# A change to a kernel

A Trainium2 kernel in Tile. Each change is traced through the code before it is run; then its result is given, and at the end why.

## The inputs

From the reference program:

~~~python
kernel_name = 'mk_decoder_postln_d1_seqx_r4_ea8e71'
~~~

The reference program's inputs, by name, type and shape:

~~~text
x: float32 [32, 256, 256]
ctx_1024: float32 [32, 256, 256]
mask_Bx1x1xS2_ik0: int32 [32, 1, 1, 256]
L0_attn_wq: float32 [256, 256]
L0_attn_wk: float32 [256, 256]
L0_attn_wv: float32 [256, 256]
L0_xattn_Wq: float32 [256, 256]
L0_xattn_bq: float32 [256]
L0_xattn_Wk: float32 [256, 256]
L0_xattn_bk: float32 [256]
L0_xattn_Wv: float32 [256, 256]
L0_xattn_bv: float32 [256]
L0_xattn_Wo: float32 [256, 256]
L0_xattn_bo: float32 [256]
L0_ffn_router_w: float32 [256, 8]
L0_ffn_router_b: float32 [8]
L0_ffn_w1: float32 [8, 256, 1024]
L0_ffn_b1: float32 [8, 1024]
L0_ffn_w2: float32 [8, 1024, 256]
L0_ffn_b2: float32 [8, 256]
~~~

## The kernel

This version passes the check below.

~~~python
from contextlib import ExitStack
import heapq
import numpy as np
import concourse.bass as bass
import concourse.tile as tile
from concourse import mybir
from concourse.masks import make_identity
F32 = mybir.dt.float32
F16 = mybir.dt.float16
I32 = mybir.dt.int32
U32 = mybir.dt.uint32
AF = mybir.ActivationFunctionType
ALU = mybir.AluOpType
AX = mybir.AxisListType
PSUM = bass.MemoryType.PSUM
DRAM = bass.MemoryType.DRAM
MANUAL = {mybir.EngineType.PE}
WS = 64.0
MS = 256.0
MSC = 64.0
EPS = 1e-5
MASKC = (61024.0, 61024.0, 22.3125)
QC = 32768.0
E = 8
D = 256
HID = 1024
NH = 16
ROW = 272
BIGID = 1 << 20
class Timeline:
    def __init__(self):
        self.heap, self.n = [], 0
    def add(self, time, gen):
        heapq.heappush(self.heap, (time, self.n, gen))
        self.n += 1
    def run(self):
        while self.heap:
            time, _, gen = heapq.heappop(self.heap)
            try:
                self.add(time + next(gen), gen)
            except StopIteration:
                pass
def decoder(tc, t, NB, CAP):
    nc = tc.nc
    ctx = ExitStack()
    NTOK = NB * 256
    ST = CAP // 128
    dram = ctx.enter_context(tc.tile_pool(name="dram", bufs=1, space=DRAM))
    const = ctx.enter_context(tc.tile_pool(name="const", bufs=1))
    buf = dram.tile([E * CAP, ROW], F32, name="buf")
    yb = dram.tile([NTOK, D], F32, name="yb")
    ident = const.tile([128, 128], F32, name="ident")
    make_identity(nc, ident)
    cst = const.tile([128, 128], F16, name="utri")
    nc.sync.dma_start(out=cst, in_=t["utri"])
    ones16 = const.tile([128, 128], F16, name="ones16")
    nc.vector.memset(ones16, 1.0)
    ropeC = const.tile([128, 2, 16], F32, name="ropeC")
    nc.sync.dma_start(out=ropeC, in_=t["ropec"])
    ropeS = const.tile([128, 2, 16], F32, name="ropeS")
    nc.sync.dma_start(out=ropeS, in_=t["ropes"])
    iota8 = const.tile([128, 8], F32, name="iota8")
    nc.sync.dma_start(out=iota8, in_=t["iota8"].partition_broadcast(128))
    ioslot = const.tile([128, 8], F32, name="ioslot")
    nc.vector.tensor_scalar(ioslot, iota8, float(CAP), None, ALU.mult)
    iotok = const.tile([128, 2], F32, name="iotok")
    nc.sync.dma_start(out=iotok, in_=t["iotok"])
    mhalf = const.tile([128, 2], F32, name="mhalf")
    nc.gpsimd.memset(mhalf, -0.5)
    cmask = const.tile([128, NH, 3], F32, name="cmask")
    for i, v in enumerate(MASKC):
        nc.gpsimd.memset(cmask[:, :, i], v)
    zrow = const.tile([128, ROW], F32, name="zrow")
    nc.gpsimd.memset(zrow, 0.0)
    nc.gpsimd.memset(zrow[:, 264:265].bitcast(I32), BIGID)
    for e in range(E):
        nc.scalar.dma_start(
            out=buf[e * CAP:(e + 1) * CAP, :].rearrange("(a p) c -> p a c", p=128),
            in_=zrow.unsqueeze(1).to_broadcast([128, ST, ROW]),
        )
    att = ExitStack()
    selfp = att.enter_context(tc.tile_pool(name="selfp", bufs=1))
    inp = att.enter_context(tc.tile_pool(name="inp", bufs=2))
    wp = att.enter_context(tc.tile_pool(name="attw", bufs=1))
    whi = wp.tile([128, 2, 1792], F16, name="whi")
    wlo = wp.tile([128, 2, 1792], F16, name="wlo")
    with tc.tile_pool(name="wst", bufs=1) as wst:
        for a, b in ((0, 512), (512, 768), (768, 1280), (1280, 1792)):
            wf = wst.tile([128, 2, b - a], F32, name=f"wf{a}")
            nc.sync.dma_start(out=wf, in_=t["wall"][:, :, a:b])
            nc.scalar.activation(whi[:, :, a:b], wf, AF.Copy, scale=WS)
            nc.vector.scalar_tensor_tensor(
                wlo[:, :, a:b], wf, WS, whi[:, :, a:b], ALU.mult, ALU.subtract)
    WQK, WV, WCQ, WCKV, WCO = (0, 512), (512, 768), (768, 1024), (1024, 1536), (1536, 1792)
    rw_hi = wp.tile([128, 2, 8], F16, name="rw_hi")
    rw_lo = wp.tile([128, 2, 8], F16, name="rw_lo")
    rwf = wp.tile([128, 2, 8], F32, name="rwf")
    nc.sync.dma_start(out=rwf, in_=t["rw"])
    nc.scalar.activation(rw_hi, rwf, AF.Copy, scale=MS)
    nc.vector.scalar_tensor_tensor(rw_lo, rwf, MS, rw_hi, ALU.mult, ALU.subtract)
    biases = wp.tile([128, 1024], F32, name="biases")
    nc.scalar.dma_start(out=biases, in_=t["bias"].partition_broadcast(128))
    bq, bk, bv, bo = (biases[:, i * 256:(i + 1) * 256] for i in range(4))
    rb = wp.tile([128, 8], F32, name="rb")
    nc.scalar.dma_start(out=rb, in_=t["rb"].partition_broadcast(128))
    mki = wp.tile([128, 2, NB], I32, name="mki")
    nc.sync.dma_start(out=mki, in_=t["mask"])
    mkf = wp.tile([128, 2, NB], F32, name="mkf")
    nc.vector.tensor_scalar(mkf, mki, 0, None, ALU.not_equal)
    mk16 = wp.tile([128, 2, NB], F16, name="mk16")
    nc.vector.tensor_copy(mk16, mkf)
    anyv = wp.tile([128, NB], F32, name="anyv")
    anys = wp.tile([128, NB], F32, name="anys")
    mka = wp.tile([128, 2, NB], F32, name="mka")
    with tc.tile_pool(name="pmask", bufs=1, space=PSUM) as pmk:
        cnt = pmk.tile([128, NB], F32, name="cnt")
        for j in range(2):
            nc.tensor.matmul(cnt, ones16, mk16[:, j, :], start=j == 0, stop=j == 1)
        nc.vector.tensor_scalar(anyv, cnt, 1.0, None, ALU.min)
    nc.vector.tensor_scalar(anys, anyv, 1.0 / WS, None, ALU.mult)
    nc.vector.tensor_tensor(mka, mkf, anyv.unsqueeze(1).to_broadcast([128, 2, NB]), ALU.subtract)
    qn, kn, vag = {}, {}, {}
    for kind, pool in (("s", selfp), ("c", wp)):
        for s in range(2):
            q = pool.tile([128, 2, 2, 8, 64], F16, name=f"qn_{kind}{s}")
            qf = q.rearrange("p a t h d -> p (a t h) d")
            nc.vector.memset(qf[:, :, 48:64], 0.0)
            nc.vector.memset(qf[:, :, 48:51], QC)
            qn[kind, s] = q
            v = pool.tile([128, 2, NH, 32], F32, name=f"vag_{kind}{s}")
            nc.gpsimd.memset(v[:, :, :, 16:32], 1.0)
            vag[kind, s] = v
        k = pool.tile([128, 2, NH, 64], F16, name=f"kn_{kind}")
        nc.vector.memset(k[:, :, :, 48:64], 0.0)
        nc.vector.memset(k[:, :, :, 51:53], MSC)
        kn[kind] = k
    NRACC = 3
    racc = [wp.tile([128, 8], F16, name=f"racc{i}") for i in range(NRACC)]
    nc.vector.memset(racc[0], 0.0)
    stk = att.enter_context(tc.tile_pool(name="stk", bufs=2))
    one = att.enter_context(tc.tile_pool(name="one", bufs=1))
    ptp = att.enter_context(tc.tile_pool(name="ptp", bufs=8))
    wrk = att.enter_context(tc.tile_pool(name="wrk", bufs=2))
    sml = att.enter_context(tc.tile_pool(name="sml", bufs=4))
    pS = att.enter_context(tc.tile_pool(name="pS", bufs=2, space=PSUM))
    pT = att.enter_context(tc.tile_pool(name="pT", bufs=2, space=PSUM))
    pA = att.enter_context(tc.tile_pool(name="pA", bufs=1, space=PSUM))
    pM = att.enter_context(tc.tile_pool(name="pM", bufs=1, space=PSUM))
    state = {}
    flat = lambda a: a.rearrange("p h d -> p (h d)")
    tok = lambda tt: slice(tt * 128, tt * 128 + 128)
    def dep(a, b):
        tc.add_manual_dep(
            a.ins, b.ins.name, mybir.DependencyInfo(
                mybir.DependencyClass.NoSync, mybir.DependencyReason.DATA), reason="order")
    def proj(ps, hi, lo, cols):
        a, b = cols
        k = 0
        for c in range(2):
            for st, w in ((hi(c), whi), (hi(c), wlo), (lo(c), whi)):
                nc.tensor.matmul(ps, st, w[:, c, a:b], start=k == 0, stop=k == 5)
                k += 1
    def load_split(src, tag):
        f = inp.tile([128, 2, 256], F32, name=f"{tag}f")
        nc.sync.dma_start(out=f, in_=src)
        h = inp.tile([128, 2, 256], F16, name=f"{tag}h")
        nc.scalar.copy(h, f)
        l = inp.tile([128, 2, 256], F16, name=f"{tag}l")
        nc.gpsimd.tensor_tensor(l, f, h, ALU.subtract)
        return h, l
    def put(dst, slots, r):
        v = dst[:, :, :, 0:48].rearrange("p a h (s d) -> p a h s d", d=16)
        his, lo = slots
        nc.scalar.copy(
            v[:, :, :, his, :],
            r.rearrange("p (a h o d) -> p a h o d", a=2, o=1, d=16).to_broadcast([128, 2, 8, 2, 16]))
        nc.gpsimd.tensor_tensor(
            v[:, :, :, lo, :], r.rearrange("p (a h d) -> p a h d", a=2, d=16), v[:, :, :, 0, :],
            ALU.subtract)
    def put_q(q, tt, r):
        put(q[:, :, tt], (slice(0, 2), 2), r)
    def put_k(k, tt, r):
        put(k[:, tt].rearrange("p (a h) d -> p a h d", a=2), (slice(0, 3, 2), 1), r)
    def tr_q(dst, q):
        nc.sync.dma_start_transpose(
            out=dst.rearrange("p a t j k -> p (a t j) k"), in_=q.rearrange("p a t h d -> p (a t h d)"))
    def tr_k(dst, k):
        nc.sync.dma_start_transpose(
            out=dst.rearrange("p t j k -> p (t j) k"), in_=k.rearrange("p t h d -> p (t h d)"))
    def stacks(kind, b):
        state["st", kind, b] = (
            stk.tile([128, 2, 8, 128], F16, name=f"k_{kind}"),
            stk.tile([128, 2, 2, 4, 128], F16, name=f"q_{kind}"),
            one.tile([128, 2, 2, 4, 128], F16, name=f"qm_{kind}"))
        return state["st", kind, b]
    def self_prep(b):
        h, l = load_split(t["xT"][:, b], "xs")
        xn = wrk.tile([128, 2, 256], F32, name="xn")
        nc.sync.dma_start(out=xn, in_=t["xn"][b])
        state["x", b] = xn
        ks, qs, _ = stacks("s", b)
        v, q, k = vag["s", b % 2], qn["s", b % 2], kn["s"]
        yield PREP[0]
        for tt in range(2):
            ts = tok(tt)
            ps = pM.tile([128, 512], F32, name="pm")
            proj(ps, lambda c: h[:, c, ts], lambda c: l[:, c, ts], WQK)
            p3 = ps.rearrange("p (h d) -> p h d", d=16)
            cb = ropeC[:, tt, :].unsqueeze(1).to_broadcast([128, 32, 16])
            sb = ropeS[:, tt, :].unsqueeze(1).to_broadcast([128, 32, 16])
            t1 = wrk.tile([128, 512], F32, name="t1")
            t2 = wrk.tile([128, 512], F32, name="t2")
            nc.vector.tensor_tensor(t1.rearrange("p (h d) -> p h d", d=16), p3, cb, ALU.mult)
            nc.vector.tensor_tensor(t2.rearrange("p (h d) -> p h d", d=16), p3, sb, ALU.mult)
            r = wrk.tile([128, 512], F32, name="r")
            two = lambda a: a.rearrange("p (a w) -> p a w", w=2)
            nc.gpsimd.tensor_tensor(two(r), two(t1), two(t2)[:, :, ::-1], ALU.add)
            put_q(q, tt, r[:, 0:256])
            put_k(k, tt, r[:, 256:512])
            if tt == 1:
                tr_q(qs, q)
                tr_k(ks, k)
            yield PREP[1 + tt]
        for tt in range(2):
            ts = tok(tt)
            pv = pM.tile([128, 512], F32, name="pm")
            proj(pv[:, 0:256], lambda c: h[:, c, ts], lambda c: l[:, c, ts], WV)
            nc.scalar.activation(
                v[:, tt, :, 0:16], pv[:, 0:256].rearrange("p (h d) -> p h d", d=16),
                AF.Copy, scale=1.0 / WS)
            yield PREP[3 + tt]
    def cross_kv(b):
        h, l = load_split(t["cT"][:, b], "xc")
        ks, _, _ = stacks("c", b)
        v, k = vag["c", b % 2], kn["c"]
        yield KV[0]
        for tt in range(2):
            ts = tok(tt)
            ps = pM.tile([128, 512], F32, name="pm")
            proj(ps, lambda c: h[:, c, ts], lambda c: l[:, c, ts], WCKV)
            r = wrk.tile([128, 256], F32, name="rk")
            nc.vector.scalar_tensor_tensor(r, ps[:, 0:256], 1.0 / WS, bk, ALU.mult, ALU.add)
            nc.vector.scalar_tensor_tensor(
                v[:, tt, :, 0:16], ps[:, 256:512].rearrange("p (h d) -> p h d", d=16), 1.0 / WS,
                bv.rearrange("p (h d) -> p h d", d=16), ALU.mult, ALU.add)
            nc.gpsimd.tensor_scalar(k[:, tt, :, 48:51], cmask, mka[:, tt, b:b + 1], None, ALU.mult)
            put_k(k, tt, r)
            if tt == 1:
                tr_k(ks, k)
            yield KV[1]
    def smax(kind, b):
        ks, qs, qm = state["st", kind, b]
        q = qn[kind, b % 2]
        mx = sml.tile([128, 2, NH], F32, name="mx")
        for J in range(4):
            for tt in range(2):
                ts = tok(tt)
                ps = pS.tile([128, 2, 2, 256], F32, name="ps")
                for j in range(2):
                    for p in range(2):
                        rows = slice(64 * p, 64 * p + 51)
                        nc.tensor.matmul(
                            ps[:, p, j, :], qs[rows, J // 2, tt, 2 * (J % 2) + j, :],
                            ks[rows, :, 2 * J + j, :],
                            start=True, stop=True)
                nc.vector.tensor_reduce(
                    mx[:, tt, 4 * J:4 * J + 4].rearrange("p (j w) -> p w j", w=2), ps, AX.X, ALU.max)
                yield SSTEP
            if J % 2 == 1:
                a = J // 2
                mh = mx[:, :, 8 * a:8 * a + 8]
                hi = q[:, a, :, :, 51]
                nc.vector.tensor_scalar(hi, mh, -1.0 / MSC, None, ALU.mult)
                nc.vector.scalar_tensor_tensor(
                    q[:, a, :, :, 52], mh, -1.0 / MSC, hi, ALU.mult, ALU.subtract)
                nc.sync.dma_start_transpose(
                    out=qm[:, a].rearrange("p t j k -> p (t j) k"),
                    in_=q[:, a].rearrange("p t h d -> p (t h d)"))
    def expav(kind, b):
        ks, _, qm = state["st", kind, b]
        v = vag[kind, b % 2]
        oT = one.tile([128, 4, 256], F32, name=f"oT_{kind}")
        state["oT", kind, b] = oT
        pts = {}
        pav = None
        def av(g, kk):
            nonlocal pav
            if g % 2 == 0 and kk == 0:
                pav = pA.tile([128, 2, 256], F32, name="pav")
            for i in range(4):
                hd = 4 * g + i
                nc.tensor.matmul(
                    pav[32 * i:32 * i + 32, g % 2, :], v[:, kk, hd, :], pts[hd][:, kk, :],
                    start=kk == 0, stop=kk == 1, tile_position=(0, 32 * i))
            if g % 2 == 1 and kk == 1:
                nc.scalar.copy(oT[:, g - 1:g + 1, :], pav)
        for j in range(8):
            ps = [pT.tile([128, 2, 256], F32, name="pt") for _ in range(2)]
            for half in range(2):
                for p in range(2):
                    rows = slice(64 * p, 64 * p + 53)
                    nc.tensor.matmul(
                        ps[p][:, half, :], ks[rows, half, j, :], qm[rows, j // 4, :, j % 4, :],
                        start=True, stop=True)
            for p in range(2):
                pt = ptp.tile([128, 2, 256], F32, name="ptsb")
                nc.scalar.activation(pt, ps[p], AF.Exp, scale=0.25)
                pts[2 * j + p] = pt
            yield 1.0
            if j >= 2:
                av(j // 2 - 1, j % 2)
            yield 1.0
        yield 1.0
        av(3, 0)
        yield 0.5
        av(3, 1)
    def out_natural(kind, b, tt):
        oT = state["oT", kind, b]
        ps = pM.tile([128, 512], F32, name="pm")
        for g in range(4):
            nc.tensor.transpose(ps[:, g * 128:(g + 1) * 128], oT[:, g, tok(tt)], ident)
        p3 = ps.rearrange("p (h d) -> p h d", d=32)
        rc = sml.tile([128, NH], F32, name="rc")
        nc.vector.reciprocal(rc, p3[:, :, 16])
        o = wrk.tile([128, 256], F32, name=f"on_{kind}")
        nc.vector.tensor_tensor(
            o.rearrange("p (h d) -> p h d", d=16), p3[:, :, 0:16],
            rc.unsqueeze(2).to_broadcast([128, NH, 16]), ALU.mult)
        return o
    def norm(y, x):
        s6 = sml.tile([128, 6], F32, name="s6")
        nc.vector.bn_stats(s6, y)
        mv = sml.tile([128, 2], F32, name="mv")
        nc.vector.bn_aggr(mv, s6)
        rs = sml.tile([128, 2], F32, name="rs")
        nc.gpsimd.tensor_scalar(rs[:, 0:1], mv[:, 1:2], EPS, None, ALU.add)
        nc.gpsimd.tensor_tensor(rs[:, 0:1], rs[:, 0:1], mhalf[:, 0:1], ALU.pow)
        nc.vector.scalar_tensor_tensor(rs[:, 1:2], mv[:, 0:1], -1.0, rs[:, 0:1], ALU.mult, ALU.mult)
        nc.scalar.activation(x, y, AF.Identity, bias=rs[:, 1:2], scale=rs[:, 0:1])
    def split(x, hl):
        nc.vector.tensor_copy(hl[:, 0:256], x)
        nc.gpsimd.tensor_tensor(hl[:, 256:512], x, hl[:, 0:256], ALU.subtract)
    def tr_x(hl, name):
        w = one.tile([128, 2, 4, 128], F16, name=name)
        nc.sync.dma_start_transpose(
            out=w.rearrange("p t c k -> p (t c) k"), in_=hl.rearrange("p t c -> p (t c)"))
        return w
    def self_fin(b):
        xn = state.pop(("x", b))
        x1b = wrk.tile([128, 2, 256], F32, name="x1b")
        state["x1b", b] = x1b
        bqa = wrk.tile([128, 256], F32, name="bqa")
        nc.vector.tensor_scalar(bqa, bq, anyv[:, b:b + 1], None, ALU.mult)
        hl = one.tile([128, 2, 512], F16, name="x1hl")
        for tt in range(2):
            o = out_natural("s", b, tt)
            y = wrk.tile([128, 256], F32, name="y1")
            nc.gpsimd.tensor_tensor(y, o, xn[:, tt, :], ALU.add)
            x1 = wrk.tile([128, 256], F32, name="x1")
            norm(y, x1)
            split(x1, hl[:, tt])
            nc.gpsimd.tensor_tensor(x1b[:, tt, :], x1, bo, ALU.add)
            if tt == 1:
                xT = tr_x(hl, "x1T")
            yield FIN[tt]
        _, qs, _ = state["st", "c", b]
        q = qn["c", b % 2]
        for tt in range(2):
            ps = pM.tile([128, 512], F32, name="pm")
            proj(ps[:, 0:256], lambda c: xT[:, tt, c, :], lambda c: xT[:, tt, 2 + c, :], WCQ)
            r = wrk.tile([128, 256], F32, name="rq")
            nc.vector.scalar_tensor_tensor(
                r, ps[:, 0:256], anys[:, b:b + 1], bqa, ALU.mult, ALU.add)
            put_q(q, tt, r)
            if tt == 1:
                tr_q(qs, q)
            yield FIN[2 + tt]
    def cross_fin(b):
        x1b = state.pop(("x1b", b))
        hl = one.tile([128, 2, 512], F16, name="ohl")
        for tt in range(2):
            o = out_natural("c", b, tt)
            split(o, hl[:, tt])
            if tt == 1:
                oTr = tr_x(hl, "oTr")
            yield FINC[tt]
        row = wrk.tile([128, 2, ROW], F32, name="row")
        x2 = wrk.tile([128, 2, 256], F32, name="x2")
        hl = row[:, :, 0:256].bitcast(F16)
        for tt in range(2):
            ps = pM.tile([128, 512], F32, name="pm")
            proj(ps[:, 0:256], lambda c: oTr[:, tt, c, :], lambda c: oTr[:, tt, 2 + c, :], WCO)
            y = wrk.tile([128, 256], F32, name="y2")
            nc.vector.scalar_tensor_tensor(
                y, ps[:, 0:256], 1.0 / WS, x1b[:, tt, :], ALU.mult, ALU.add)
            norm(y, x2[:, tt, :])
            split(x2[:, tt, :], hl[:, tt])
            if tt == 1:
                xT = one.tile([128, 2, 4, 128], F16, name="x2T")
                for u in range(2):
                    nc.sync.dma_start_transpose(out=xT[:, u], in_=hl[:, u])
            yield FINC[2 + tt]
        nc.sync.dma_start(
            out=yb[b * 256:(b + 1) * 256, :].rearrange("(a p) c -> p a c", p=128), in_=x2)
        pr = pM.tile([128, 512], F32, name="pm")
        lg = pr[:, 0:16].rearrange("p (t e) -> p t e", e=8)
        for tt in range(2):
            k = 0
            for c in range(2):
                for st, w in ((c, rw_hi), (c, rw_lo), (2 + c, rw_hi)):
                    nc.tensor.matmul(
                        lg[:, tt, :], xT[:, tt, st, :], w[:, c, :], start=k == 0, stop=k == 5)
                    k += 1
        l = sml.tile([128, 2, 8], F32, name="l")
        nc.vector.scalar_tensor_tensor(
            l, lg, 1.0 / MS, rb.unsqueeze(1).to_broadcast([128, 2, 8]), ALU.mult, ALU.add)
        m = sml.tile([128, 2], F32, name="m")
        nc.vector.tensor_reduce(m, l, AX.X, ALU.max)
        nc.vector.tensor_tensor(l, l, m.unsqueeze(2).to_broadcast([128, 2, 8]), ALU.subtract)
        ex = sml.tile([128, 2, 8], F32, name="ex")
        nc.scalar.activation(ex, l, AF.Exp)
        s = sml.tile([128, 2], F32, name="s")
        nc.vector.tensor_reduce(s, ex, AX.X, ALU.add)
        rc = sml.tile([128, 2], F32, name="rcs")
        nc.vector.reciprocal(rc, s)
        gates = row[:, :, 256:264]
        nc.vector.tensor_tensor(gates, ex, rc.unsqueeze(2).to_broadcast([128, 2, 8]), ALU.mult)
        nc.gpsimd.tensor_scalar(
            row[:, :, 264].bitcast(I32), iotok, float(b * 256), None, ALU.add)
        nc.gpsimd.memset(row[:, :, 265:ROW], 0.0)
        m8 = sml.tile([128, 2, 8], F32, name="m8")
        i8 = sml.tile([128, 2, 8], U32, name="i8")
        for tt in range(2):
            nc.vector.max(m8[:, tt, :], gates[:, tt, :])
            nc.vector.max_index(i8[:, tt, :], m8[:, tt, :], gates[:, tt, :])
        ix = sml.tile([128, 2, 2], F32, name="ix")
        nc.vector.tensor_copy(ix, i8[:, :, 0:2])
        oh = sml.tile([128, 4, 8], F32, name="oh")
        nc.vector.tensor_tensor(
            oh, iota8.unsqueeze(1).to_broadcast([128, 4, 8]),
            ix.rearrange("p t c -> p (t c)").unsqueeze(2).to_broadcast([128, 4, 8]), ALU.is_equal)
        oh4 = oh.rearrange("p (t c) e -> p t c e", c=2)
        mk = sml.tile([128, 2, 8], F16, name="mk")
        nc.vector.tensor_tensor(mk, oh4[:, :, 0, :], oh4[:, :, 1, :], ALU.add)
        yield FINC[4]
        r0, r1 = racc[b % NRACC], racc[(b + 1) % NRACC]
        pp = pM.tile([128, 512], F32, name="pm")
        pos = pp[:, 0:16].rearrange("p (t e) -> p t e", e=8)
        nc.tensor.matmul(pos[:, 0, :], cst, mk[:, 0, :], start=True, stop=False)
        nc.tensor.matmul(pos[:, 0, :], ones16, r0, start=False, stop=True)
        nc.tensor.matmul(pos[:, 1, :], cst, mk[:, 1, :], start=True, stop=False)
        nc.tensor.matmul(pos[:, 1, :], ones16, mk[:, 0, :], start=False, stop=False)
        nc.tensor.matmul(pos[:, 1, :], ones16, r0, start=False, stop=True)
        rt = sml.tile([128, 8], F16, name="rt")
        nc.vector.tensor_tensor(rt, mk[:, 0, :], mk[:, 1, :], ALU.add)
        nc.vector.tensor_tensor(r1, r0, rt, ALU.add)
        ov = sml.tile([128, 2, 8], F32, name="ov")
        nc.vector.tensor_scalar(ov, pos, float(CAP), float(BIGID), ALU.is_ge, ALU.mult)
        sl = sml.tile([128, 2, 8], F32, name="sl")
        nc.vector.tensor_tensor(sl, pos, ioslot.unsqueeze(1).to_broadcast([128, 2, 8]), ALU.add)
        nc.vector.tensor_tensor(sl, sl, ov, ALU.add)
        sel = sml.tile([128, 2, 2, 8], F32, name="sel")
        nc.vector.tensor_tensor(
            sel, oh4, sl.unsqueeze(2).to_broadcast([128, 2, 2, 8]), ALU.mult)
        six = sml.tile([128, 2, 2], F32, name="six")
        nc.vector.tensor_reduce(six, sel, AX.X, ALU.add)
        sxi = sml.tile([128, 4], I32, name="sxi")
        nc.vector.tensor_copy(sxi, six.rearrange("p t c -> p (t c)"))
        for tt in range(2):
            for c in range(2):
                nc.gpsimd.indirect_dma_start(
                    buf[:], bass.IndirectOffsetOnAxis(ap=sxi[:, 2 * tt + c:2 * tt + c + 1], axis=0),
                    row[:, tt, :], None, bounds_check=E * CAP - 1, oob_is_err=False)
    SSTEP = 1.85
    PREP = (7.0, 2.5, 6.0, 5.0, 0.0)
    KV = (7.0, 2.0)
    FIN = (1.5, 8.5, 1.7, 0.0)
    FINC = (1.5, 7.0, 1.5, 9.0, 5.0)
    PER = 32.0
    tl = Timeline()
    for b in range(NB):
        z = PER * b
        tl.add(z - 30.0, self_prep(b))
        tl.add(z + 0.0, smax("s", b))
        tl.add(z + 13.5, expav("s", b))
        tl.add(z + 27.0, cross_kv(b))
        tl.add(z + 32.5, self_fin(b))
        tl.add(z + 50.0, smax("c", b))
        tl.add(z + 63.5, expav("c", b))
        tl.add(z + 82.5, cross_fin(b))
    with tc.manual_schedule(engines=MANUAL):
        tl.run()
    att.close()
    with tc.tile_pool(name="ew", bufs=2) as ew, tc.tile_pool(name="est", bufs=2) as est, \
            tc.tile_pool(name="ex", bufs=2) as exq, tc.tile_pool(name="eh", bufs=2) as eh, \
            tc.tile_pool(name="ec", bufs=1) as ec, tc.tile_pool(name="eo", bufs=4) as eo, \
            tc.tile_pool(name="p1", bufs=4, space=PSUM) as p1, \
            tc.tile_pool(name="p2", bufs=4, space=PSUM) as p2:
        b1t = ec.tile([128, E, 8], F32, name="b1t")
        nc.scalar.dma_start(out=b1t, in_=t["b1"])
        for e in range(E):
            w1h = ew.tile([128, 2, HID], F16, name="w1h")
            w1l = ew.tile([128, 2, HID], F16, name="w1l")
            w2h = ew.tile([128, 8, D], F16, name="w2h")
            w2l = ew.tile([128, 8, D], F16, name="w2l")
            for src, hh, ll, n in ((t["w1"][e], w1h, w1l, 2), (t["w2"][e], w2h, w2l, 8)):
                wf = est.tile([128, n, 2048 // n], F32, name="wf")
                nc.sync.dma_start(out=wf, in_=src.rearrange("(c p) n -> p c n", p=128))
                nc.scalar.activation(hh, wf, AF.Copy, scale=MS)
                nc.vector.scalar_tensor_tensor(ll, wf, MS, hh, ALU.mult, ALU.subtract)
            b2t = ew.tile([128, D], F32, name="b2t")
            nc.sync.dma_start(out=b2t, in_=t["b2"][e:e + 1, :].partition_broadcast(128))
            meta = ew.tile([128, ST, 9], F32, name="meta")
            nc.sync.dma_start(
                out=meta, in_=buf[e * CAP:(e + 1) * CAP, 256:265].rearrange("(a p) c -> p a c", p=128))
            c0 = 0
            while c0 < CAP:
                n = min(512, CAP - c0)
                xe = exq.tile([128, 4, 512], F16, name="xe")
                nc.sync.dma_start_transpose(
                    out=xe[:, :, 0:n],
                    in_=buf[e * CAP + c0:e * CAP + c0 + n, 0:256].bitcast(F16))
                hh = eh.tile([128, 8, 512], F16, name="hh")
                hl = eh.tile([128, 8, 512], F16, name="hl")
                for hc in range(8):
                    ps = p1.tile([128, 512], F32, name="ph")
                    k = 0
                    hs = slice(hc * 128, hc * 128 + 128)
                    for c in range(2):
                        for w, xi in ((w1h, c), (w1l, c), (w1h, 2 + c)):
                            nc.tensor.matmul(
                                ps[:, 0:n], w[:, c, hs], xe[:, xi, 0:n], start=k == 0, stop=k == 5)
                            k += 1
                    hf = eo.tile([128, 512], F32, name="hf")
                    nc.scalar.activation(
                        hf[:, 0:n], ps[:, 0:n], AF.Gelu, bias=b1t[:, e, hc:hc + 1], scale=1.0 / MS)
                    nc.vector.tensor_copy(hh[:, hc, 0:n], hf[:, 0:n])
                    nc.gpsimd.tensor_tensor(hl[:, hc, 0:n], hf[:, 0:n], hh[:, hc, 0:n], ALU.subtract)
                for s in range(n // 128):
                    ss = slice(s * 128, s * 128 + 128)
                    po = p2.tile([128, 512], F32, name="po")
                    k = 0
                    for hc in range(8):
                        for st, w in ((hh, w2h), (hh, w2l), (hl, w2h)):
                            nc.tensor.matmul(
                                po[:, 0:256], st[:, hc, ss], w[:, hc, :], start=k == 0, stop=k == 23)
                            k += 1
                    a = c0 // 128 + s
                    o = eo.tile([128, D], F32, name="o")
                    nc.vector.scalar_tensor_tensor(o, po[:, 0:256], 1.0 / MS, b2t, ALU.mult, ALU.add)
                    og = eo.tile([128, D], F32, name="og")
                    nc.vector.tensor_scalar(og, o, meta[:, a, e:e + 1], None, ALU.mult)
                    nc.gpsimd.indirect_dma_start(
                        yb[:], bass.IndirectOffsetOnAxis(ap=meta[:, a, 8:9].bitcast(I32), axis=0),
                        og, None, bounds_check=NTOK - 1, oob_is_err=False, compute_op=ALU.add)
                c0 += n
    with tc.tile_pool(name="fy", bufs=4) as fy, tc.tile_pool(name="fs", bufs=6) as fs:
        for b in range(NB):
            y = fy.tile([128, 2, D], F32, name="y")
            nc.sync.dma_start(
                out=y, in_=yb[b * 256:(b + 1) * 256, :].rearrange("(a p) c -> p a c", p=128))
            o = fy.tile([128, 2, D], F32, name="o")
            mv = fs.tile([128, 2, 2], F32, name="mv")
            for tt in range(2):
                s6 = fs.tile([128, 6], F32, name="s6")
                nc.vector.bn_stats(s6, y[:, tt, :])
                nc.vector.bn_aggr(mv[:, tt, :], s6)
            rs = fs.tile([128, 2, 2], F32, name="rs")
            nc.gpsimd.tensor_scalar(rs[:, :, 0], mv[:, :, 1], EPS, None, ALU.add)
            nc.gpsimd.tensor_tensor(rs[:, :, 0], rs[:, :, 0], mhalf, ALU.pow)
            nc.vector.scalar_tensor_tensor(
                rs[:, :, 1], mv[:, :, 0], -1.0, rs[:, :, 0], ALU.mult, ALU.mult)
            nc.scalar.activation(
                o[:, 0, :], y[:, 0, :], AF.Identity, bias=rs[:, 0, 1:2], scale=rs[:, 0, 0:1])
            nc.gpsimd.tensor_scalar(
                o[:, 1, :], y[:, 1, :], mv[:, 1, 0:1], rs[:, 1, 0:1], ALU.subtract, ALU.mult)
            nc.scalar.dma_start(
                out=t["out"][b * 256:(b + 1) * 256, :].rearrange("(a p) c -> p a c", p=128), in_=o)
    ctx.close()
def tables():
    pos = np.arange(256, dtype=np.float32)
    inv = (np.float32(1.0) / np.float32(10000.0) ** (np.arange(0, 16, 2, dtype=np.float32) / np.float32(16)))
    ang = np.outer(pos, inv.astype(np.float32)).astype(np.float32)
    c = np.cos(ang).astype(np.float32) / np.float32(WS)
    s = np.sin(ang).astype(np.float32) / np.float32(WS)
    C = np.repeat(c, 2, axis=1)
    S = np.stack([s, -s], axis=2).reshape(256, 16)
    lay = lambda a: np.ascontiguousarray(a.reshape(2, 128, 16).transpose(1, 0, 2))
    p = np.arange(128)
    return {
        "ropec": lay(C), "ropes": lay(S),
        "utri": (p[:, None] < p[None, :]).astype(np.float16),
        "iota8": np.arange(8, dtype=np.float32)[None, :],
        "iotok": (p[:, None] + 128 * np.arange(2)[None, :]).astype(np.float32),
    }
def layout(i):
    A = lambda n: np.asarray(i[n])
    x = A("x")
    ctx = A("ctx_1024")
    NB = x.shape[0]
    chunk = lambda w: np.ascontiguousarray(w.reshape(2, 128, -1).transpose(1, 0, 2))
    tr = lambda a: np.ascontiguousarray(a.reshape(NB, 256, 2, 128).transpose(3, 0, 2, 1))
    wall = np.concatenate([A("L0_attn_wq").T, A("L0_attn_wk").T, A("L0_attn_wv").T,
                           A("L0_xattn_Wq").T, A("L0_xattn_Wk").T, A("L0_xattn_Wv").T,
                           A("L0_xattn_Wo").T], axis=1)
    d = {
        "xT": tr(x), "cT": tr(ctx),
        "xn": np.ascontiguousarray(x.reshape(NB, 2, 128, 256).transpose(0, 2, 1, 3)),
        "mask": np.ascontiguousarray(A("mask_Bx1x1xS2_ik0").reshape(NB, 2, 128).transpose(2, 1, 0)),
        "wall": chunk(wall),
        "rw": chunk(A("L0_ffn_router_w")),
        "bias": np.concatenate([A("L0_xattn_b" + c) for c in "qkvo"])[None, :],
        "rb": A("L0_ffn_router_b")[None, :],
        "w1": A("L0_ffn_w1"), "w2": A("L0_ffn_w2"), "b2": A("L0_ffn_b2"),
        "b1": np.ascontiguousarray(A("L0_ffn_b1").reshape(8, 8, 128).transpose(2, 0, 1)),
    }
    d.update(tables())
    return d
def build(arrays, NB, CAP):
    import concourse.bacc as bacc
    nc = bacc.Bacc("TRN2", target_bir_lowering=False, num_devices=1)
    t = {}
    for k, a in arrays.items():
        t[k] = nc.dram_tensor(f"in_{k}", a.shape, mybir.dt.from_np(a.dtype), kind="ExternalInput").ap()
    t["out"] = nc.dram_tensor("out_0", (NB * 256, 256), F32, kind="ExternalOutput").ap()
    with tile.TileContext(nc) as tc:
        decoder(tc, t, NB, CAP)
    return nc
def kernel(**inputs):
    from concourse.bass_utils import run_bass_kernel_spmd
    arrays = layout(inputs)
    NB = arrays["xT"].shape[1]
    CAP = max(1, -(-NB * 256 * 5 // (E * 4)))
    nc = build(arrays, NB, CAP)
    r = run_bass_kernel_spmd(nc, [{f"in_{k}": a for k, a in arrays.items()}], core_ids=[0])
    return r.results[0]["out_0"].reshape(NB, 256, 256)
~~~

## The check

Each version is built for the chip and then run in the instruction-level simulator with its race detector on. The run must end, and the outputs must be finite and agree with the reference within bounds. A version can fail by a data race, a semaphore race, a deadlock, NaN or inf, wrong values, a read of memory that it has not written, or a refusal by the build. The simulator fills memory that was never written with NaN and refuses most reads of bytes that still belong to an earlier tile. Tile gives a tile its slot at its first write; tiles of one tag take their slots in the order in which the code first writes them, while other ready work may be reordered; a deadlock over slots is found when the kernel is built.

## Change 1, to the kernel above

~~~diff
--- before.py
+++ after.py
@@ -119,7 +119,7 @@
         nc.vector.tensor_scalar(anyv, cnt, 1.0, None, ALU.min)
     nc.vector.tensor_scalar(anys, anyv, 1.0 / WS, None, ALU.mult)
     nc.vector.tensor_tensor(mka, mkf, anyv.unsqueeze(1).to_broadcast([128, 2, NB]), ALU.subtract)
-    qn, kn, vag = {}, {}, {}
+    qn, kn, knf, vag = {}, {}, {}, {}
     for kind, pool in (("s", selfp), ("c", wp)):
         for s in range(2):
             q = pool.tile([128, 2, 2, 8, 64], F16, name=f"qn_{kind}{s}")
@@ -130,16 +130,19 @@
             v = pool.tile([128, 2, NH, 32], F32, name=f"vag_{kind}{s}")
             nc.gpsimd.memset(v[:, :, :, 16:32], 1.0)
             vag[kind, s] = v
-        k = pool.tile([128, 2, NH, 64], F16, name=f"kn_{kind}")
-        nc.vector.memset(k[:, :, :, 48:64], 0.0)
-        nc.vector.memset(k[:, :, :, 51:53], MSC)
-        kn[kind] = k
+        k = pool.tile([128, 2, 8, 256], F16, name=f"kn_{kind}")
+        nc.gpsimd.memset(k, 0.0)
+        kd = k[:, :, :, 64:192].rearrange("p t j (w d) -> p t j w d", w=2)
+        for tt in range(2):
+            nc.vector.memset(kd[:, tt, :, :, 51:53], MSC)
+        kn[kind] = kd
+        knf[kind] = k
     NRACC = 3
     racc = [wp.tile([128, 8], F16, name=f"racc{i}") for i in range(NRACC)]
     nc.vector.memset(racc[0], 0.0)
     stk = att.enter_context(tc.tile_pool(name="stk", bufs=2))
     one = att.enter_context(tc.tile_pool(name="one", bufs=1))
-    ptp = att.enter_context(tc.tile_pool(name="ptp", bufs=8))
+    ptp = att.enter_context(tc.tile_pool(name="ptp", bufs=7))
     wrk = att.enter_context(tc.tile_pool(name="wrk", bufs=2))
     sml = att.enter_context(tc.tile_pool(name="sml", bufs=4))
     pS = att.enter_context(tc.tile_pool(name="pS", bufs=2, space=PSUM))
@@ -161,7 +164,7 @@
                 nc.tensor.matmul(ps, st, w[:, c, a:b], start=k == 0, stop=k == 5)
                 k += 1
     def load_split(src, tag):
-        f = inp.tile([128, 2, 256], F32, name=f"{tag}f")
+        f = one.tile([128, 2, 256], F32, name=f"{tag}f")
         nc.sync.dma_start(out=f, in_=src)
         h = inp.tile([128, 2, 256], F16, name=f"{tag}h")
         nc.scalar.copy(h, f)
@@ -171,26 +174,26 @@
     def put(dst, slots, r):
         v = dst[:, :, :, 0:48].rearrange("p a h (s d) -> p a h s d", d=16)
         his, lo = slots
-        nc.scalar.copy(
-            v[:, :, :, his, :],
-            r.rearrange("p (a h o d) -> p a h o d", a=2, o=1, d=16).to_broadcast([128, 2, 8, 2, 16]))
-        nc.gpsimd.tensor_tensor(
-            v[:, :, :, lo, :], r.rearrange("p (a h d) -> p a h d", a=2, d=16), v[:, :, :, 0, :],
-            ALU.subtract)
+        _, a, h, d = r.shape
+        nc.scalar.copy(v[:, :, :, his, :], r.unsqueeze(3).to_broadcast([128, a, h, 2, d]))
+        nc.gpsimd.tensor_tensor(v[:, :, :, lo, :], r, v[:, :, :, 0, :], ALU.subtract)
     def put_q(q, tt, r):
-        put(q[:, :, tt], (slice(0, 2), 2), r)
+        if tt == 0:
+            nc.gpsimd.memset(q.rearrange("p a t h d -> p (a t h) d")[:, :, 51:53], 0.0)
+        put(q[:, :, tt], (slice(0, 2), 2), r.rearrange("p (a h d) -> p a h d", a=2, d=16))
     def put_k(k, tt, r):
-        put(k[:, tt].rearrange("p (a h) d -> p a h d", a=2), (slice(0, 3, 2), 1), r)
+        put(k[:, tt], (slice(0, 3, 2), 1),
+            r.rearrange("p (j w d) -> p j w d", w=2, d=16)[:, :, ::-1, :])
     def tr_q(dst, q):
         nc.sync.dma_start_transpose(
             out=dst.rearrange("p a t j k -> p (a t j) k"), in_=q.rearrange("p a t h d -> p (a t h d)"))
-    def tr_k(dst, k):
+    def tr_k(dst, kind, tt):
         nc.sync.dma_start_transpose(
-            out=dst.rearrange("p t j k -> p (t j) k"), in_=k.rearrange("p t h d -> p (t h d)"))
+            out=dst[:, tt], in_=knf[kind][:, tt].rearrange("p j d -> p (j d)"))
     def stacks(kind, b):
         state["st", kind, b] = (
-            stk.tile([128, 2, 8, 128], F16, name=f"k_{kind}"),
-            stk.tile([128, 2, 2, 4, 128], F16, name=f"q_{kind}"),
+            stk.tile([128, 2, NH, 128], F16, name=f"k_{kind}"),
+            one.tile([128, 2, 2, 4, 128], F16, name=f"q_{kind}"),
             one.tile([128, 2, 2, 4, 128], F16, name=f"qm_{kind}"))
         return state["st", kind, b]
     def self_prep(b):
@@ -212,14 +215,13 @@
             t2 = wrk.tile([128, 512], F32, name="t2")
             nc.vector.tensor_tensor(t1.rearrange("p (h d) -> p h d", d=16), p3, cb, ALU.mult)
             nc.vector.tensor_tensor(t2.rearrange("p (h d) -> p h d", d=16), p3, sb, ALU.mult)
-            r = wrk.tile([128, 512], F32, name="r")
             two = lambda a: a.rearrange("p (a w) -> p a w", w=2)
-            nc.gpsimd.tensor_tensor(two(r), two(t1), two(t2)[:, :, ::-1], ALU.add)
-            put_q(q, tt, r[:, 0:256])
-            put_k(k, tt, r[:, 256:512])
+            nc.gpsimd.tensor_tensor(two(t1), two(t1), two(t2)[:, :, ::-1], ALU.add)
+            put_q(q, tt, t1[:, 0:256])
+            put_k(k, tt, t1[:, 256:512])
+            tr_k(ks, "s", tt)
             if tt == 1:
                 tr_q(qs, q)
-                tr_k(ks, k)
             yield PREP[1 + tt]
         for tt in range(2):
             ts = tok(tt)
@@ -243,10 +245,11 @@
             nc.vector.scalar_tensor_tensor(
                 v[:, tt, :, 0:16], ps[:, 256:512].rearrange("p (h d) -> p h d", d=16), 1.0 / WS,
                 bv.rearrange("p (h d) -> p h d", d=16), ALU.mult, ALU.add)
-            nc.gpsimd.tensor_scalar(k[:, tt, :, 48:51], cmask, mka[:, tt, b:b + 1], None, ALU.mult)
+            nc.gpsimd.tensor_scalar(
+                k[:, tt, :, :, 48:51], cmask.rearrange("p (j w) c -> p j w c", w=2),
+                mka[:, tt, b:b + 1], None, ALU.mult)
             put_k(k, tt, r)
-            if tt == 1:
-                tr_k(ks, k)
+            tr_k(ks, "c", tt)
             yield KV[1]
     def smax(kind, b):
         ks, qs, qm = state["st", kind, b]
@@ -255,16 +258,13 @@
         for J in range(4):
             for tt in range(2):
                 ts = tok(tt)
-                ps = pS.tile([128, 2, 2, 256], F32, name="ps")
-                for j in range(2):
-                    for p in range(2):
-                        rows = slice(64 * p, 64 * p + 51)
-                        nc.tensor.matmul(
-                            ps[:, p, j, :], qs[rows, J // 2, tt, 2 * (J % 2) + j, :],
-                            ks[rows, :, 2 * J + j, :],
-                            start=True, stop=True)
-                nc.vector.tensor_reduce(
-                    mx[:, tt, 4 * J:4 * J + 4].rearrange("p (j w) -> p w j", w=2), ps, AX.X, ALU.max)
+                ps = pS.tile([128, 4, 256], F32, name="ps")
+                for i in range(4):
+                    h = 4 * J + i
+                    nc.tensor.matmul(
+                        ps[:, i, :], qs[:, h // 8, tt, (h // 2) % 4, :], ks[:, :, h ^ 1, :],
+                        start=True, stop=True)
+                nc.vector.tensor_reduce(mx[:, tt, 4 * J:4 * J + 4], ps, AX.X, ALU.max)
                 yield SSTEP
             if J % 2 == 1:
                 a = J // 2
@@ -296,11 +296,10 @@
                 nc.scalar.copy(oT[:, g - 1:g + 1, :], pav)
         for j in range(8):
             ps = [pT.tile([128, 2, 256], F32, name="pt") for _ in range(2)]
-            for half in range(2):
-                for p in range(2):
-                    rows = slice(64 * p, 64 * p + 53)
+            for p in range(2):
+                for half in range(2):
                     nc.tensor.matmul(
-                        ps[p][:, half, :], ks[rows, half, j, :], qm[rows, j // 4, :, j % 4, :],
+                        ps[p][:, half, :], ks[:, half, (2 * j + p) ^ 1, :], qm[:, j // 4, :, j % 4, :],
                         start=True, stop=True)
             for p in range(2):
                 pt = ptp.tile([128, 2, 256], F32, name="ptsb")
@@ -384,8 +383,8 @@
             if tt == 1:
                 oTr = tr_x(hl, "oTr")
             yield FINC[tt]
-        row = wrk.tile([128, 2, ROW], F32, name="row")
-        x2 = wrk.tile([128, 2, 256], F32, name="x2")
+        row = one.tile([128, 2, ROW], F32, name="row")
+        x2 = one.tile([128, 2, 256], F32, name="x2")
         hl = row[:, :, 0:256].bitcast(F16)
         for tt in range(2):
             ps = pM.tile([128, 512], F32, name="pm")
@@ -472,7 +471,7 @@
                     buf[:], bass.IndirectOffsetOnAxis(ap=sxi[:, 2 * tt + c:2 * tt + c + 1], axis=0),
                     row[:, tt, :], None, bounds_check=E * CAP - 1, oob_is_err=False)
     SSTEP = 1.85
-    PREP = (7.0, 2.5, 6.0, 5.0, 0.0)
+    PREP = (7.0, 2.5, 5.0, 2.5, 0.0)
     KV = (7.0, 2.0)
     FIN = (1.5, 8.5, 1.7, 0.0)
     FINC = (1.5, 7.0, 1.5, 9.0, 5.0)
@@ -480,10 +479,10 @@
     tl = Timeline()
     for b in range(NB):
         z = PER * b
-        tl.add(z - 30.0, self_prep(b))
+        tl.add(z - 24.0, self_prep(b))
         tl.add(z + 0.0, smax("s", b))
         tl.add(z + 13.5, expav("s", b))
-        tl.add(z + 27.0, cross_kv(b))
+        tl.add(z + 29.0, cross_kv(b))
         tl.add(z + 32.5, self_fin(b))
         tl.add(z + 50.0, smax("c", b))
         tl.add(z + 63.5, expav("c", b))
~~~

### Trace

1. The hunks, in order.
- A `knf` dict is added. `kn_{kind}` becomes [128,2,8,256] F16, zeroed on GpSimd, with `kd` a view of columns 64:192 and MSC at 51:53.
- `ptp` goes from 8 to 7 buffers (tag `ptsb`).
- `load_split`'s f moves from `inp` (2 buffers) to `one` (1).
- `put`, `put_q` and `put_k` take 4-D operands. `put_q` zeroes 51:53 at tt 0, and `put_k` reverses each head pair.
- `tr_k` runs once per tt. `k_*` doubles to 16 chunks, and `q_*` moves from `stk` to `one`.
- `self_prep` drops `r` and adds in place into `t1`. The cross mask write is reshaped.
- `smax` and `expav` contract over all 128 rows with `ks[..., h ^ 1, :]`.
- `row` and `x2` move to `one`. PREP shortens, `self_prep` starts at z-24 and `cross_kv` at z+29.

2. Does `h ^ 1` choose the right keys? In each 256-column group, 64:128 holds w=0 and 128:192 holds w=1. The `[:, :, ::-1, :]` makes w=0 head 2j+1 and w=1 head 2j. The transpose cuts chunks of 128: chunk 2j has zeros in rows 0-63 and head 2j+1 in rows 64-127; chunk 2j+1 has head 2j in rows 0-63 and zeros below. Head 0 reads chunk 1, head 1 chunk 0, head 15 chunk 14. These match q's rows 64*(h%2), so the mapping holds.

3. Do the extra rows add anything? `smax` once stopped at row 51 and now meets MSC in rows 51:53. The new memset of `[:, :, 51:53]` to 0.0 precedes `tr_q`, so `qs` holds zeros there. Later `smax` writes 51 and 52 and transposes into `qm`. Rows 53:64 are zero in both operands, and the other head meets zero keys. The values agree with the old form.

4. Operands. GpSimd's subtraction in `put` has three free dims (8,2,16) on each operand. The ScalarE copy's source has steps 32, -16, 0, 1: four free dims. The Trainium skill's SBUF page describes an operand as a start address and step/count pairs in a 4-D layout, with partitions counted apart. The old copy also had four free dims as written, but some could merge. The builder's exact limit for this copy is not printed, so a small doubt remains. `t1 = t1 + swapped t2` overlaps `t1` only element on element.

5. Space, in bytes per partition. Added: kn 2*4096 and k 4*4096, 24576. Removed: ptsb 2048, f 4096, q 8192, r 4096, row 2176, x2 2048, 22656. Net is +1920. The sum at NB=32:
- const about 2688, selfp 24576, inp 8192, wp about 44416
- stk 32768, one 43136, ptp 14336, wrk 32768, sml 4736

The total is 207616 against about 212,800 (about 208 KiB), about 5,200 free, so no refusal over space follows. PSUM is unchanged: `ps` is still 4 KiB, each 256-column output inside one bank.

6. Single-buffered `q_s`: `tr_q` of b is traced at z-24+7+2.5 = z-14.5, which is 17.5 on the clock of b-1. The last `smax` step there is at 12.95, so the slot's readers come earlier. `q_c`: written at z+44.2; the previous `smax("c")` ends near z+32.8. `row`: written from z+91, last read in the segment at z+106.5, next write at z+123. These slots close by trace order.

7. Seven `ptsb` slots inside one `expav`. At j=3, heads 0..5 occupy six slots, head 6 takes the seventh, and head 7 needs one of heads 0..3, which `av(0, 1)` reads last. The PE's next instructions of this generator are `av(0, 1)`, and they need only heads 0..3. ACT waits while PE proceeds, so alone this is no cycle.

8. Do two `expav` generators overlap? `expav("c", b-2)` starts at 32(b-2)+63.5, that is z-0.5. `expav("s", b)` starts at z+13.5. The first has its j=7 step at z-0.5+14 = z+13.5 exactly, `av(2, 1)` at z+14.5, and `av(3, 1)` at z+17. So there is overlap, first for `expav("c", 0)` and `expav("s", 2)` at time 77.5. All these numbers are exact in binary.

9. Tie order at 77.5: the heap compares n. The self generator still has its n from the first `tl.add`, while the cross one has been re-added often. The self j=0 step is therefore traced first, then cross j=7, then at 78.5 `av(2, 1)`.

10. Slots at that moment. Cross heads 8..13 are live, since j=4,5,6 wrote them; heads 8..11 are freed only by `av(2, 1)`, and `av(1, 1)` freed 4..7 at j=5. That is six of seven.
- Self head 0 takes the seventh.
- Self head 1's `nc.scalar.activation(pt, ps[p], AF.Exp, scale=0.25)` has no slot until `av(2, 1)` ends.
- Cross j=7 needs two `pt` tiles. `pT` has `bufs=2`, both held by self j=0. The exp of self head 0 frees one; the other is freed only by the exp of self head 1.

11. The cycle: the PE matmul of cross j=7 into `ps[1]` waits for the exp of self head 1. That exp waits for a `ptsb` slot, which waits for `av(2, 1)`. `av(2, 1)` is later on PE, whose order is kept by `tc.manual_schedule(engines=MANUAL)` with `MANUAL = {mybir.EngineType.PE}`. With the tie reversed, cross head 15 would lack a slot and self j=0's `ps[1]` would block the same way.

12. Did eight slots avoid it? Six live plus self heads 0 and 1 make eight. Both exps run and free both `pt` banks, and cross j=7's matmuls issue. Its exps wait, and the next PE work that touches these tiles is `av(2, 1)`, which frees four. Eight was the exact need, and other generators' PE work does not read `ptsb`. The new 7 is one short, as `tiles of one tag` must be written in code order and no other tile can be freed first.

13. Weighing: layout, values and space hold. The slot cycle is fixed by the trace order once NB is at least 3, and does not depend on timing. It rests on PE keeping traced order under `manual_schedule`, whose body is not printed. The remaining doubt on the ScalarE operand is weaker. The forecast is a deadlock over `ptsb` and `pt` slots, found when the kernel is built.

Verdict before the run: it deadlocks (chance of passing: 17 in 100).

### Result

The version deadlocked.

~~~text
DeadlockException: Deadlock detected!
Tile xsf_3067 (needed by I-3068, InstDMACopy from kernel.py::168) is waiting for a slot of tag 'xsf' (without tag= or offset=, a tile's tag is its name) of pool 'one' (bufs=1); all of that tag's slots are held by xsf_2403.
Tile xsh_2405 (needed by I-2406, InstTensorCopy from kernel.py::170) is waiting for a slot of tag 'xsh' (without tag= or offset=, a tile's tag is its name) of pool 'inp' (bufs=2); all of that tag's slots are held by xsh_1109, xsh_1741.
Tile xn_1745 (needed by I-1746, InstDMACopy from kernel.py::202) is waiting for a slot of tag 'xn' (without tag= or offset=, a tile's tag is its name) of pool 'wrk' (bufs=2); all of that tag's slots are held by xn_1113, xn_648.
Tile xcf_3482 (needed by I-3483, InstDMACopy from kernel.py::168) is waiting for a slot of tag 'xcf' (without tag= or offset=, a tile's tag is its name) of pool 'one' (bufs=1); all of that tag's slots are held by xcf_2818.
Tile bqa_2867 (needed by I-2868, InstTensorScalarPtr from kernel.py::352) is waiting for a slot of tag 'bqa' (without tag= or offset=, a tile's tag is its name) of pool 'wrk' (bufs=2); all of that tag's slots are held by bqa_1539, bqa_2203.
Tile ptsb_1203 (needed by I-1204, InstActivation from kernel.py::306) is waiting for a slot of tag 'ptsb' (without tag= or offset=, a tile's tag is its name) of pool 'ptp' (bufs=7); all of that tag's slots are held by ptsb_1103, ptsb_1105, ptsb_1134, ptsb_1136, ptsb_1167, ptsb_1169, ptsb_1201.
Tile xch_2820 (needed by I-2821, InstTensorCopy from kernel.py::170) is waiting for a slot of tag 'xch' (without tag= or offset=, a tile's tag is its name) of pool 'inp' (bufs=2); all of that tag's slots are held by xch_1492, xch_2156.
Tile pt_1206 (needed by I-1209, InstMatmult from kernel.py::301) is waiting for a slot of tag 'pt' (without tag= or offset=, a tile's tag is its name) of pool 'pT' (bufs=2); all of that tag's slots are held by pt_1196, pt_1205.
[cut]
~~~

## Trying a fix

Steps 10 to 12 found this: ptsb_1203 is self head 1's exp tile; pt_1206 is cross j=7's `ps[1]`, needed by I-1209. The seven held `ptsb` tiles are cross heads 8 to 13 plus self head 0 (ptsb_1201). Restore the eighth slot in `ptp`.

~~~diff
--- before.py
+++ after.py
@@ -143,5 +143,5 @@
     stk = att.enter_context(tc.tile_pool(name="stk", bufs=2))
     one = att.enter_context(tc.tile_pool(name="one", bufs=1))
-    ptp = att.enter_context(tc.tile_pool(name="ptp", bufs=7))
+    ptp = att.enter_context(tc.tile_pool(name="ptp", bufs=8))
     wrk = att.enter_context(tc.tile_pool(name="wrk", bufs=2))
     sml = att.enter_context(tc.tile_pool(name="sml", bufs=4))
~~~

Six live cross tiles plus self heads 0 and 1 fill eight slots; both exps run, both `pt` slots return, and `av(2, 1)` can issue. The kernel before the change used eight with the same `expav` start times. Step 5's total rises from 207616 to 209664 bytes, leaving about 3,200 of about 212,800. What remains is a hidden fault: a refused four-dimensional ScalarE operand, or one of the new single slots, although their writes follow the earlier reads in trace order. Chance of passing: 84 in 100.

The patched version passed the check.

The run confirms that eight `ptsb` slots end the deadlock and that the four-dimensional ScalarE operand and the new single buffers pass the check; nothing ran on a chip. The patch cures the fault for the check and adds no order. It gives up one line of the change, the cut of `ptp`, which costs 2048 bytes per partition.

## Why change 1 failed

The deciding rule is a count: where two `expav` generators meet, `ptp` needs a slot for each live head and for both new heads of the pair, because PE must pass the other generator's matmuls, which need the `pt` tiles of those two exps, before the `av` that frees older heads. It comes from the code's start times and PE's traced order, and the message bears it out. The eighth slot protected these lines before the change, which left the `expav` start times alone.

On a chip. The build stops while the instructions are being ordered, so no program exists and nothing reaches a chip.

The trace in hindsight. Steps 8 to 12 decided it, and they hold. The start times and the live heads recount from the code.

Step 11 rested on the unprinted body of `manual_schedule`; the reported cycle supports it. Step 4's doubt about the copy's four free dims is settled for build and simulator, since the patched version keeps that operand and passes. Its sizes (8,2,16) are those of `put_k`; for `put_q` they are (2,8,16), also three free dims.

To carry over. When a change cuts a pool's `bufs` under a manually ordered engine, merge the generators' step times, and at each meeting count live tiles of the tag plus new ones. Where they exceed the slots, check that the freeing instruction is not queued behind one that waits, directly or over another tag such as `pt`, for the instruction that lacks the slot.
